# Vector engine order at the seam between the feed-forward phase and the second layer's first tiles

A Trainium2 kernel in raw Bass, reviewed for correctness before it was run.

## The reference

~~~python
import numpy as np
import jax
import jax.numpy as jnp
def _softmax(x, axis=-1):
    return jax.nn.softmax(x, axis=axis)
def _gelu(x):
    return jax.nn.gelu(x, approximate=True)
def _silu(x):
    return jax.nn.silu(x)
def _sigmoid(x):
    return jax.nn.sigmoid(x)
def _layernorm(x, axis=-1, eps=1e-05):
    m = jnp.mean(x, axis=axis, keepdims=True)
    v = jnp.var(x, axis=axis, keepdims=True)
    return (x - m) / jnp.sqrt(v + eps)
def _scatter_add(tgt, idx, src, axis=0):
    return tgt.at[idx].add(src)
def _segment_sum(src, seg, n):
    return jax.ops.segment_sum(src, seg, n)
kernel_name = 'mk_cond_seq_d2_seqx_r8_a4cafb'
def setup_inputs(seed: int=0):
    np.random.seed(seed)
    _w = jnp.asarray
    def _rec_inputs():
        import jax
        import jax.numpy as jnp
        _rk = jax.random.key(seed)
        x = 7.22e-05 + 1 * jax.random.normal(jax.random.fold_in(_rk, 1), (16, 128, 128), jnp.float32)
        _lenS = 128 - jax.random.randint(jax.random.fold_in(_rk, 7), (16,), 0, max(1, 128 // 4) + 1, jnp.int32)
        _lenS2 = 128 - jax.random.randint(jax.random.fold_in(_rk, 8), (16,), 0, max(1, 128 // 4) + 1, jnp.int32)
        cond_1024 = 0.0061147 + 1.02565 * jax.random.normal(jax.random.fold_in(_rk, 11), (16, 128), jnp.float32)
        return (x, cond_1024)
    x, cond_1024 = _rec_inputs()
    def _L0_cond_setup():
        import jax, jax.numpy as jnp
        import numpy as np
        D_MODEL = 128
        NHEAD = 16
        HEAD_DIM = D_MODEL // NHEAD
        D_FF = 512
        EPS = 1e-05
        def _layernorm(x):
            mu = jnp.mean(x, axis=-1, keepdims=True)
            var = jnp.var(x, axis=-1, keepdims=True)
            return (x - mu) * jax.lax.rsqrt(var + EPS)
        key = jax.random.key(seed)
        ks = jax.random.split(key, 16)
        B, N = (4, 256)
        s = 0.02
        inp = {'x': jax.random.normal(ks[0], (B, N, D_MODEL), jnp.float32), 'c': jax.random.normal(ks[1], (B, D_MODEL), jnp.float32), 'W_ada': jax.random.normal(ks[2], (D_MODEL, 6 * D_MODEL), jnp.float32) * s, 'b_ada': jnp.zeros((6 * D_MODEL,), jnp.float32), 'Wq': jax.random.normal(ks[3], (D_MODEL, D_MODEL), jnp.float32) * s, 'bq': jnp.zeros((D_MODEL,), jnp.float32), 'Wk': jax.random.normal(ks[4], (D_MODEL, D_MODEL), jnp.float32) * s, 'bk': jnp.zeros((D_MODEL,), jnp.float32), 'Wv': jax.random.normal(ks[5], (D_MODEL, D_MODEL), jnp.float32) * s, 'bv': jnp.zeros((D_MODEL,), jnp.float32), 'Wo': jax.random.normal(ks[6], (D_MODEL, D_MODEL), jnp.float32) * s, 'bo': jnp.zeros((D_MODEL,), jnp.float32), 'W1': jax.random.normal(ks[7], (D_MODEL, D_FF), jnp.float32) * s, 'b1': jnp.zeros((D_FF,), jnp.float32), 'W2': jax.random.normal(ks[8], (D_FF, D_MODEL), jnp.float32) * s, 'b2': jnp.zeros((D_MODEL,), jnp.float32)}
        return inp
    _L0_cond_all = _L0_cond_setup()
    _L0_cond_in = {k: v for k, v in _L0_cond_all.items() if k in ('W_ada', 'b_ada', 'Wq', 'bq', 'Wk', 'bk', 'Wv', 'bv', 'Wo', 'bo', 'W1', 'b1', 'W2', 'b2')}
    del _L0_cond_all
    def _L1_cond_setup():
        import jax, jax.numpy as jnp
        import numpy as np
        B, N, D = (2, 256, 128)
        H, HD = (16, 64)
        E, DD = (8, 512)
        EPS = 1e-05
        def _ln(x, g, b):
            m = jnp.mean(x, axis=-1, keepdims=True)
            v = jnp.var(x, axis=-1, keepdims=True)
            return (x - m) * jax.lax.rsqrt(v + EPS) * g + b
        key = jax.random.key(seed)
        ks = jax.random.split(key, 16)
        s = 0.02
        return {'x': jax.random.normal(ks[0], (B, N, D), jnp.float32), 't': jax.random.normal(ks[1], (B, 1, D), jnp.float32), 'W_ada': jax.random.normal(ks[2], (D, D), jnp.float32) * s, 'b_ada': jnp.zeros((D,), jnp.float32), 'ln1_g': jnp.ones((D,), jnp.float32), 'ln1_b': jnp.zeros((D,), jnp.float32), 'Wqkv': jax.random.normal(ks[3], (3 * H * HD, D), jnp.float32) * s, 'qn_g': jnp.ones((HD,), jnp.float32), 'qn_b': jnp.zeros((HD,), jnp.float32), 'kn_g': jnp.ones((HD,), jnp.float32), 'kn_b': jnp.zeros((HD,), jnp.float32), 'Wout': jax.random.normal(ks[4], (D, H * HD), jnp.float32) * s, 'mlp_g': jnp.ones((D,), jnp.float32), 'mlp_b': jnp.zeros((D,), jnp.float32), 'Wgate': jax.random.normal(ks[5], (E, D), jnp.float32) * s, 'fc1s': jax.random.normal(ks[6], (E, DD, D), jnp.float32) * s, 'b1s': jnp.zeros((E, DD), jnp.float32), 'fc2s': jax.random.normal(ks[7], (E, D, DD), jnp.float32) * s, 'b2s': jnp.zeros((E, D), jnp.float32)}
    _L1_cond_all = _L1_cond_setup()
    _L1_cond_in = {k: v for k, v in _L1_cond_all.items() if k in ('W_ada', 'b_ada', 'ln1_g', 'ln1_b', 'Wqkv', 'qn_g', 'qn_b', 'kn_g', 'kn_b', 'Wout', 'mlp_g', 'mlp_b', 'Wgate', 'fc1s', 'b1s', 'fc2s', 'b2s')}
    del _L1_cond_all
    return {'x': x, 'cond_1024': cond_1024, 'L0_cond_W_ada': _L0_cond_in['W_ada'], 'L0_cond_b_ada': _L0_cond_in['b_ada'], 'L0_cond_Wq': _L0_cond_in['Wq'], 'L0_cond_bq': _L0_cond_in['bq'], 'L0_cond_Wk': _L0_cond_in['Wk'], 'L0_cond_bk': _L0_cond_in['bk'], 'L0_cond_Wv': _L0_cond_in['Wv'], 'L0_cond_bv': _L0_cond_in['bv'], 'L0_cond_Wo': _L0_cond_in['Wo'], 'L0_cond_bo': _L0_cond_in['bo'], 'L0_cond_W1': _L0_cond_in['W1'], 'L0_cond_b1': _L0_cond_in['b1'], 'L0_cond_W2': _L0_cond_in['W2'], 'L0_cond_b2': _L0_cond_in['b2'], 'L1_cond_W_ada': _L1_cond_in['W_ada'], 'L1_cond_b_ada': _L1_cond_in['b_ada'], 'L1_cond_ln1_g': _L1_cond_in['ln1_g'], 'L1_cond_ln1_b': _L1_cond_in['ln1_b'], 'L1_cond_Wqkv': _L1_cond_in['Wqkv'], 'L1_cond_qn_g': _L1_cond_in['qn_g'], 'L1_cond_qn_b': _L1_cond_in['qn_b'], 'L1_cond_kn_g': _L1_cond_in['kn_g'], 'L1_cond_kn_b': _L1_cond_in['kn_b'], 'L1_cond_Wout': _L1_cond_in['Wout'], 'L1_cond_mlp_g': _L1_cond_in['mlp_g'], 'L1_cond_mlp_b': _L1_cond_in['mlp_b'], 'L1_cond_Wgate': _L1_cond_in['Wgate'], 'L1_cond_fc1s': _L1_cond_in['fc1s'], 'L1_cond_b1s': _L1_cond_in['b1s'], 'L1_cond_fc2s': _L1_cond_in['fc2s'], 'L1_cond_b2s': _L1_cond_in['b2s']}
def reference(x, cond_1024, L0_cond_W_ada, L0_cond_b_ada, L0_cond_Wq, L0_cond_bq, L0_cond_Wk, L0_cond_bk, L0_cond_Wv, L0_cond_bv, L0_cond_Wo, L0_cond_bo, L0_cond_W1, L0_cond_b1, L0_cond_W2, L0_cond_b2, L1_cond_W_ada, L1_cond_b_ada, L1_cond_ln1_g, L1_cond_ln1_b, L1_cond_Wqkv, L1_cond_qn_g, L1_cond_qn_b, L1_cond_kn_g, L1_cond_kn_b, L1_cond_Wout, L1_cond_mlp_g, L1_cond_mlp_b, L1_cond_Wgate, L1_cond_fc1s, L1_cond_b1s, L1_cond_fc2s, L1_cond_b2s):
    import jax
    import jax.numpy as jnp
    def _L0_cond_ref(x, c, W_ada, b_ada, Wq, bq, Wk, bk, Wv, bv, Wo, bo, W1, b1, W2, b2):
        import jax, jax.numpy as jnp
        import numpy as np
        D_MODEL = 128
        NHEAD = 16
        HEAD_DIM = D_MODEL // NHEAD
        D_FF = 512
        EPS = 1e-05
        def _layernorm(x):
            mu = jnp.mean(x, axis=-1, keepdims=True)
            var = jnp.var(x, axis=-1, keepdims=True)
            return (x - mu) * jax.lax.rsqrt(var + EPS)
        B, N, _ = x.shape
        ada = (c @ W_ada + b_ada)[:, None, :]
        shift1, scale1, gate1, shift2, scale2, gate2 = jnp.split(ada, 6, axis=-1)
        h = _layernorm(x) * (1.0 + scale1) + shift1
        Q = (h @ Wq + bq).reshape(B, N, NHEAD, HEAD_DIM)
        K = (h @ Wk + bk).reshape(B, N, NHEAD, HEAD_DIM)
        V = (h @ Wv + bv).reshape(B, N, NHEAD, HEAD_DIM)
        scores = jnp.einsum('bqhd,bkhd->bhqk', Q, K) / np.sqrt(HEAD_DIM).astype(np.float32)
        attn = jax.nn.softmax(scores, axis=-1)
        attn_out = jnp.einsum('bhqk,bkhd->bqhd', attn, V).reshape(B, N, D_MODEL)
        attn_out = attn_out @ Wo + bo
        x = x + gate1 * attn_out
        h = _layernorm(x) * (1.0 + scale2) + shift2
        ff = jax.nn.gelu(h @ W1 + b1, approximate=False) @ W2 + b2
        return x + gate2 * ff
    def _L1_cond_ref(x, t, W_ada, b_ada, ln1_g, ln1_b, Wqkv, qn_g, qn_b, kn_g, kn_b, Wout, mlp_g, mlp_b, Wgate, fc1s, b1s, fc2s, b2s):
        import jax, jax.numpy as jnp
        import numpy as np
        B, N, D = (2, 256, 128)
        H, HD = (16, 64)
        E, DD = (8, 512)
        EPS = 1e-05
        def _ln(x, g, b):
            m = jnp.mean(x, axis=-1, keepdims=True)
            v = jnp.var(x, axis=-1, keepdims=True)
            return (x - m) * jax.lax.rsqrt(v + EPS) * g + b
        b, n, d = x.shape
        shift = jax.nn.silu(t) @ W_ada.T + b_ada
        h = _ln(x, ln1_g, ln1_b) + shift
        qkv = (h @ Wqkv.T).reshape(b, n, 3, H, HD)
        q = _ln(qkv[:, :, 0].transpose(0, 2, 1, 3), qn_g, qn_b)
        k = _ln(qkv[:, :, 1].transpose(0, 2, 1, 3), kn_g, kn_b)
        v = qkv[:, :, 2].transpose(0, 2, 1, 3)
        scores = jnp.einsum('bhnd,bhmd->bhnm', q, k) / jnp.sqrt(jnp.float32(HD))
        attn = jax.nn.softmax(scores, axis=-1)
        o = jnp.einsum('bhnm,bhmd->bhnd', attn, v)
        o = o.transpose(0, 2, 1, 3).reshape(b, n, H * HD)
        x = x + o @ Wout.T
        tok = x.reshape(-1, d)
        bs = tok.shape[0]
        gate = jax.nn.softmax(tok @ Wgate.T, axis=-1)
        k_cap = bs // E
        vals, idx = jax.lax.top_k(gate.T, k_cap)
        idx_flat = idx.T.reshape(-1)
        w = vals.T
        g = _ln(tok[idx_flat], mlp_g, mlp_b).reshape(k_cap, E, d)
        y = jnp.einsum('ked,ehd->keh', g, fc1s) + b1s
        y = jax.nn.gelu(y, approximate=True)
        y = jnp.einsum('keh,edh->ked', y, fc2s) + b2s
        y = y * w[..., None]
        tok = tok.at[idx_flat].add(y.reshape(-1, d))
        return tok.reshape(x.shape)
    x = _L0_cond_ref(x, cond_1024, L0_cond_W_ada, L0_cond_b_ada, L0_cond_Wq, L0_cond_bq, L0_cond_Wk, L0_cond_bk, L0_cond_Wv, L0_cond_bv, L0_cond_Wo, L0_cond_bo, L0_cond_W1, L0_cond_b1, L0_cond_W2, L0_cond_b2)
    x = _L1_cond_ref(x, cond_1024[:, None, :], L1_cond_W_ada, L1_cond_b_ada, L1_cond_ln1_g, L1_cond_ln1_b, L1_cond_Wqkv, L1_cond_qn_g, L1_cond_qn_b, L1_cond_kn_g, L1_cond_kn_b, L1_cond_Wout, L1_cond_mlp_g, L1_cond_mlp_b, L1_cond_Wgate, L1_cond_fc1s, L1_cond_b1s, L1_cond_fc2s, L1_cond_b2s)
    return x
_drawn_inputs = setup_inputs
def setup_inputs(seed=0):
    import zlib
    import numpy as np
    out = dict(_drawn_inputs(seed))
    spreads = {'L0_cond_b_ada': (0.0, 0.564),
     'L0_cond_bq': (0.0, 0.8),
     'L0_cond_bk': (0.0, 0.8),
     'L0_cond_bv': (0.0, 0.8),
     'L0_cond_bo': (0.0, 0.336),
     'L0_cond_b1': (0.0, 0.8),
     'L0_cond_b2': (0.0, 0.319),
     'L1_cond_b_ada': (0.0, 0.546),
     'L1_cond_ln1_g': (1.0, 0.6),
     'L1_cond_ln1_b': (0.0, 0.528),
     'L1_cond_qn_g': (1.0, 0.6),
     'L1_cond_qn_b': (0.0, 0.8),
     'L1_cond_kn_g': (1.0, 0.6),
     'L1_cond_kn_b': (0.0, 0.8),
     'L1_cond_mlp_g': (1.0, 0.6),
     'L1_cond_mlp_b': (0.0, 0.8),
     'L1_cond_b1s': (0.0, 0.8),
     'L1_cond_b2s': (0.0, 0.467)}
    factors = {'L0_cond_Wq': 8.0,
     'L0_cond_Wk': 8.0,
     'L0_cond_Wv': 8.0,
     'L0_cond_Wo': 8.0,
     'L0_cond_W1': 4.095,
     'L0_cond_W2': 3.686,
     'L1_cond_W_ada': 2.762,
     'L1_cond_Wgate': 2.978,
     'L1_cond_fc1s': 5.719,
     'L1_cond_fc2s': 5.176}
    for name, (base, spread) in spreads.items():
        noise = np.random.default_rng([zlib.crc32(name.encode()), seed]).standard_normal(out[name].shape)
        drawn = base * np.exp(spread * noise) if base else spread * noise
        out[name] = jnp.asarray(drawn.astype(out[name].dtype))
    for name, factor in factors.items():
        out[name] = (out[name] * factor).astype(out[name].dtype)
    return out
~~~

## The kernel before

This version passed the check below.

Parts that the change does not touch are left out, as marked.

~~~python
from contextlib import ExitStack
import numpy as np
import concourse.bass as bass
from concourse import mybir
B, N, D = 16, 128, 128
H0, HD0 = 16, 8
F0, FC0 = 512, 4
H1, HD1 = 16, 64
HP = H1 // 2
E, DD, DC = 8, 512, 4
CAP = B * N // E
HALVES = CAP // 128
GH = 4
NG = H0 // GH
ROW = D + E
EPS = 1e-5
GATE_BITS = 30
DIGIT = 3
ROUNDS = GATE_BITS // DIGIT
NCAND = 2 ** DIGIT - 1
_WIDTHS = [("ident", 128), ("headmask", H0), ("same", 128), ("before", 128), ("emask", E),
           ("slots", CAP), ("base", 1), ("slotid", HALVES), ("unit", ROUNDS)]
# ... lines 23 to 26 left out
CONST_W = _at
_PW = [("b_ada", 6), ("bq", 1), ("bk", 1), ("bv", 1), ("bo", 1), ("b1", FC0), ("b2", 1), ("b_ada1", 1),
# ... lines 29 to 34 left out
PARAM_W = _at
def cond_seq_kernel(nc, x, const, bits, param, w_ada, wqkv0, wo, w1, w2, w_ada1, wqkv1, wout,
                    fc1, fc2, b2s, out, rows):
    f32, bf16, i32 = mybir.dt.float32, mybir.dt.bfloat16, mybir.dt.int32
    ALU, ACT, AX = mybir.AluOpType, mybir.ActivationFunctionType, mybir.AxisListType
    ctx = ExitStack()
    with ctx:
        def sb(name, shape, dt=f32):
            return ctx.enter_context(nc.sbuf_tensor(name, shape, dt))
        def sem(name):
            return ctx.enter_context(nc.semaphore(name))
        K = sb("K", [128, CONST_W])
        P = sb("P", [128, PARAM_W])
        BITS = sb("BITS", [128, ROUNDS * NCAND], i32)
# ... lines 49 to 74 left out
        X = sb("X", [128, B, D])
# ... lines 76 to 86 left out
        EX = sb("EX", [128, H0, 128])
# ... lines 88 to 108 left out
        QT = sb("QT", [128, HP, 128])
        KT = sb("KT", [128, HP, 128])
# ... lines 111 to 116 left out
        G = sb("G", [128, B, E])
        R = sb("R", [128, B, ROW])
# ... lines 119 to 126 left out
        GP = sb("GP", [128, B, E])
        GT = sb("GT", [128, 128])
# ... lines 129 to 141 left out
        CC = sb("CC", [128, 130])
# ... lines 143 to 145 left out
        CE = sb("CE", [128, E, 130], bf16)
# ... lines 147 to 150 left out
        GX = sb("GX", [128, E, HALVES, ROW])
        gT = sb("gT", [128, 2, CAP])
        yh = sb("yh", [128, 2, DC, CAP])
        Y = sb("Y", [128, E, HALVES, D])
        PS = ctx.enter_context(nc.psum_tensor("PS", [128, 8, 512], f32))
# ... lines 156 to 168 left out
        S = {n: sem(n) for n in names if n != "e_gx"}
# ... lines 170 to 176 left out
        SB = (2, 0)
# ... lines 178 to 202 left out
        def _(pe):
# ... lines 204 to 323 left out
            NB = B // 4
# ... lines 325 to 742 left out
        def _(dve):
            V = nc.vector
# ... lines 745 to 752 left out
            dve.wait_ge(pre_ada, 1)
            V.tensor_tensor(adaT[:, :, :], PS[:, 0, 0:6 * B].rearrange("p (j b) -> p j b", b=B),
                            p("b_ada").unsqueeze(2).to_broadcast([128, 6, B]), ALU.add).then_inc(pre_adab, 1)
            dve.wait_ge(pre_adab, 1)
            sc = adaT[:, :, :].rearrange("p (t j) b -> p t j b", t=2)[:, :, 1, :]
            V.tensor_scalar_add(sc, sc, 1.0).then_inc(pre_adab, 1)
            dve.wait_ge(pre_e, 1)
            V.tensor_scalar_add(sT2[:, :], sT[:, :], 1.0).then_inc(pre_e1, 1)
            dve.wait_ge(pre_e1, 1)
            V.reciprocal(sT2[:, :], sT2[:, :]).then_inc(pre_r, 1)
            dve.wait_ge(pre_r, 1)
            V.tensor_tensor(sT[:, :], p("cT"), sT2[:, :], ALU.mult).then_inc(pre_s, 1)
            dve.wait_ge(pre_sh, 1)
            V.tensor_scalar(shT[:, :], PS[:, 1, 0:B], p("b_ada1"), p("ln1_b"), ALU.add, ALU.add)\
                .then_inc(pre_shb, 1)
            dve.wait_ge(pre_shb, 1)
            dve.wait_ge(pre_adab, 2)
            V.tensor_copy(identb[:, :], ident).then_inc(pre_sel, 1)
            def step0(b, ln, front, attn, tail):
                m, n, t = b + 2, b + 1, b - 1
                if front:
                    dve.wait_ge(S["a_xT"], n * 1 + 1)
                    if later(n):
                        dve.wait_ge(S["a_vp"], n * 1)
                    V.tensor_scalar(hT[:, :], PS[:, 6, 0:128], adaT[:, 1, bass.ds(n, 1)],
                                    adaT[:, 0, bass.ds(n, 1)], ALU.mult, ALU.add).then_inc(S["a_hT"], 1)
                if front:
                    dve.wait_ge(S["a_qk"], n * 1 + 1)
                    if later(n):
                        dve.wait_ge(S["a_qm"], n * NG)
                    V.tensor_scalar_add(qT[:, :], PS[:, 5, 0:128], p("bq")).then_inc(S["a_qT"], 1)
                    if later(n):
                        dve.wait_ge(S["a_s"], n * NG)
                    V.tensor_scalar_add(kb[:, :], PS[:, 5, 128:256], p("bk")).then_inc(S["a_kb"], 1)
                if ln:
                    xb = X[:, m, :]
                    V.bn_stats(st[:, 0, :], xb).then_inc(S["a_st"], 1)
                    dve.wait_ge(S["a_st"], m * 1 + 1)
                    if later(m):
                        dve.wait_ge(S["a_ve"], m * 1)
                    V.memset(tick[:, :], 0.0)
                    V.bn_aggr(mv[:, 0, :], st[:, 0, :]).then_inc(S["a_mv"], 1)
                if tail:
                    dve.wait_ge(S["a_ot"], t * 1 + 1)
                    ot = bank(7).rearrange("p (h w) -> p h w", w=32)
                    V.reciprocal(rec0[:, :], ot[:, :, HD0]).then_inc(S["a_rec"], 1)
                    dve.wait_ge(S["a_rec"], t * 1 + 1)
                    V.tensor_tensor(o0[:, :, :], ot[:, :, 0:HD0],
                                    rec0[:, :].unsqueeze(2).to_broadcast([128, H0, HD0]), ALU.mult)\
                        .then_inc(S["a_o"], 1)
                    dve.wait_ge(S["a_oo"], t * 1 + 1)
                    V.tensor_scalar_add(o0T[:, :], PS[:, 7, 0:128], p("bv")).then_inc(S["a_o2"], 1)
                for g in range(NG):
                    if g == 1 and tail:
                        dve.wait_ge(S["a_wo"], t * 1 + 1)
                        V.tensor_scalar(aT[:, :], PS[:, 7, 128:256], p("bo"), adaT[:, 2, bass.ds(t, 1)],
                                        ALU.add, ALU.mult).then_inc(S["a_aT"], 1)
                    if g == 3 and ln:
                        dve.wait_ge(S["a_rs"], m * 1 + 1)
                        dve.wait_ge(S["a_mv"], m * 1 + 1)
                        if later(m):
                            dve.wait_ge(S["a_xT"], m * 1)
                        V.tensor_scalar(xn[:, :], xb, mv[:, 0, 0:1], rstd[:, 0:1], ALU.subtract, ALU.mult)\
                            .then_inc(S["a_xn"], 1)
                    if front:
                        if later(n):
                            dve.wait_ge(S["a_sT"], b * NG + g + 1)
                        dve.wait_ge(S["a_s"], n * NG + g + 1)
                        V.tensor_reduce(mneg[:, GH * g:GH * g + GH],
                                        bank(2 + g % 2).rearrange("p (h k) -> p h k", h=GH), AX.X, ALU.max,
                                        negate=True).then_inc(S["a_m"], 1)
                if tail:
                    dve.wait_ge(S["a_xo"], t * 1 + 1)
                    xt = X[:, t, :]
                    V.tensor_tensor(xt, PS[:, 7, 0:128], xt, ALU.add).then_inc(S["a_x1"], 1)
            dve.wait_ge(ld_x, 16)
            step0(-2, True, False, False, False)
            step0(-1, True, True, False, False)
            step0(0, True, True, True, False)
            step0(1, True, True, True, True)
            dve.wait_ge(ld_w1, 16)
            wqk = Wqkv1[:, 0:2 * H1 * HD1].rearrange("p (h d) -> p h d", d=HD1)
            V.tensor_reduce(wmean[:, :], wqk, AX.X, ALU.add).then_inc(pre_wm, 1)
            dve.wait_ge(pre_wm, 1)
            V.tensor_scalar_mul(wmean[:, :], wmean[:, :], 1.0 / HD1).then_inc(pre_wc, 1)
            dve.wait_ge(pre_wc, 1)
            for j in range(2):
                V.tensor_tensor(wqk[:, H1 * j:H1 * j + H1, :], wqk[:, H1 * j:H1 * j + H1, :],
                                wmean[:, H1 * j:H1 * j + H1].unsqueeze(2).to_broadcast([128, H1, HD1]),
                                ALU.subtract).then_inc(pre_wcs, 1)
            with dve.Fori(2, B - 2) as b:
                step0(b, True, True, True, True)
            NB = B // 4
            def stats_ff(n):
                dve.wait_ge(S["a_x1"], 4 * n + 4)
                for j in range(4):
                    ins = V.bn_stats(st[:, j, :], X[:, 4 * n + j, :])
                ins.then_inc(S["b_st"], 1)
                dve.wait_ge(S["b_st"], n + 1)
                if n:
                    dve.wait_ge(S["b_ve"], n)
                else:
                    dve.wait_ge(S["a_xn"], B)
                for j in range(4):
                    ins = V.bn_aggr(mv[:, j, :], st[:, j, :])
                ins.then_inc(S["b_mv"], 1)
            def norm_ff(n):
                dve.wait_ge(S["b_mv"], n + 1)
                dve.wait_ge(S["b_rs"], n + 1)
                if n >= 2:
                    dve.wait_ge(S["b_xT"], n - 1)
                for j in range(4):
                    ins = V.tensor_scalar(xnB[:, n % 2, j, :], X[:, 4 * n + j, :], mv[:, j, 0:1], rstd[:, j:j + 1],
                                          ALU.subtract, ALU.mult)
                ins.then_inc(S["b_xn"], 1)
            def shift_ff(n):
                dve.wait_ge(S["b_xT"], n + 1)
                if n >= 2:
                    dve.wait_ge(S["b_f1"], FC0 * (n - 1))
                for j in range(4):
                    t = 4 * n + j
                    ins = V.tensor_scalar(hB[:, n % 2, 128 * j:128 * j + 128], PS[:, 6, 128 * j:128 * j + 128],
                                          adaT[:, 4, t:t + 1], adaT[:, 3, t:t + 1], ALU.mult, ALU.add)
                ins.then_inc(S["b_hT"], 1)
            def gate_ff(n):
                dve.wait_ge(S["b_f2"], FC0 * (n + 1))
                if n:
                    dve.wait_ge(S["b_fT"], n)
                for j in range(4):
                    t = 4 * n + j
                    ins = V.tensor_scalar(fB[:, 128 * j:128 * j + 128], PS[:, 0, 128 * j:128 * j + 128], p("b2"),
                                          adaT[:, 5, t:t + 1], ALU.add, ALU.mult)
                ins.then_inc(S["b_f"], 1)
            def add_ff(n):
                dve.wait_ge(S["b_fT"], n + 1)
                xs = X[:, 4 * n:4 * n + 4, :].rearrange("p b d -> p (b d)")
                V.tensor_tensor(xs, bank(1), xs, ALU.add).then_inc(S["b_x2"], 1)
            def norm1(m):
                xb = X[:, m, :]
                V.bn_stats(st[:, 0, :], xb).then_inc(S["c_st"], 1)
                dve.wait_ge(S["c_st"], m * 1 + 1)
                if later(m):
                    dve.wait_ge(S["c_ve"], m * 1)
                V.memset(tick[:, :], 0.0)
                V.bn_aggr(mv[:, 0, :], st[:, 0, :]).then_inc(S["c_mv"], 1)
                dve.wait_ge(S["c_rs"], m * 1 + 1)
                dve.wait_ge(S["c_mv"], m * 1 + 1)
                if later(m):
                    dve.wait_ge(S["c_xT"], m * 1)
                V.tensor_scalar(xn[:, :], xb, mv[:, 0, 0:1], rstd[:, 0:1], ALU.subtract, ALU.mult)\
                    .then_inc(S["c_xn"], 1)
            def hidden1(m):
                dve.wait_ge(S["c_xT"], m * 1 + 1)
                if later(m):
                    dve.wait_ge(S["c_qk"], m * 4)
                    dve.wait_ge(S["c_hv"], m * 1)
                V.tensor_scalar(hT[:, :], PS[:, 3, 0:128], p("ln1_g"), shT[:, bass.ds(m, 1)],
                                ALU.mult, ALU.add).then_inc(S["c_hT"], 1)
            def reduce_sq(m, j):
                dve.wait_ge(S["c_sq"], m * 4 + j + 1)
                if later(m):
                    dve.wait_ge(S["c_sse"], m * 4 + j - 3)
                V.tensor_reduce(ss[:, j, :], sq[:, j % 2, :].rearrange("p (h d) -> p h d", d=HD1), AX.X, ALU.add)\
                    .then_inc(S["c_ss"], 1)
            def scale_qk(m, j):
                dve.wait_ge(S["c_rq"], m * 4 + j + 1)
                dve.wait_ge(S["c_qr"], m * 4 + j + 1)
                if later(m):
                    dve.wait_ge(S["c_T"], m * 4 + j - 3)
                V.tensor_tensor(qn[:, j, :].rearrange("p (h d) -> p h d", d=HD1),
                                qr[:, j, :].rearrange("p (h d) -> p h d", d=HD1),
                                rq[:, j, :].unsqueeze(2).to_broadcast([128, 8, HD1]), ALU.mult)\
                    .then_inc(S["c_qn"], 1)
            def maxima(n, g):
                dve.wait_ge(S["c_s"], n * NG + g + 1)
                if g == 0 and later(n):
                    dve.wait_ge(S["c_sT"], n * NG)
                V.tensor_reduce(mneg[:, GH * g:GH * g + GH],
                                bank(SB[g % 2]).rearrange("p (h k) -> p h k", h=GH), AX.X, ALU.max,
                                negate=True).then_inc(S["c_m"], 1)
            def keep_h(m):
                if later(m):
                    dve.wait_ge(S["c_vp"], m * 2)
                V.tensor_copy(hv[:, :], hT[:, :]).then_inc(S["c_hv"], 1)
            stats_ff(0)
            step0(B - 2, False, True, True, True)
            norm_ff(0)
            stats_ff(1)
            step0(B - 1, False, False, True, True)
            norm_ff(1)
            shift_ff(0)
            stats_ff(2)
            step0(B, False, False, False, True)
            shift_ff(1)
            norm_ff(2)
            stats_ff(3)
            norm_ff(3)
            gate_ff(0)
            shift_ff(2)
            add_ff(0)
            gate_ff(1)
            shift_ff(3)
            add_ff(1)
            norm1(0)
            hidden1(0)
            norm1(1)
            reduce_sq(0, 0)
            reduce_sq(0, 1)
            gate_ff(2)
            reduce_sq(0, 2)
            reduce_sq(0, 3)
            add_ff(2)
            V.tensor_copy(hv[:, :], hT[:, :]).then_inc(S["c_hv"], 1)
            hidden1(1)
            for j in range(4):
                scale_qk(0, j)
                reduce_sq(1, j)
            gate_ff(3)
            maxima(0, 0)
            maxima(0, 1)
            add_ff(3)
            maxima(0, 2)
            maxima(0, 3)
            for j in range(4):
                scale_qk(1, j)
            keep_h(1)
            def step1(b, front1, front2, attn, tail):
                m, n, t = b + 2, b + 1, b - 1
                def scale_o(g):
                    dve.wait_ge(S["c_pv"], b * NG + g + 1)
                    v = PS[:, 5 + g % 2, 0:GH * (HD1 + 1)].rearrange("p (h w) -> p h w", w=HD1 + 1)
                    V.reciprocal(rec1[:, GH * g:GH * g + GH], v[:, :, HD1]).then_inc(S["c_rec"], 1)
                    dve.wait_ge(S["c_rec"], b * NG + g + 1)
                    if later(b) and g == 0:
                        dve.wait_ge(S["c_oT"], b * 2)
                    heads = o1[:, 8 * (g // 2):8 * (g // 2) + 8, :].rearrange("p (i two) d -> p two i d", two=2)
                    V.tensor_tensor(heads[:, g % 2, :, :], v[:, :, 0:HD1],
                                    rec1[:, GH * g:GH * g + GH].unsqueeze(2).to_broadcast([128, GH, HD1]),
                                    ALU.mult).then_inc(S["c_o"], 1)
                if front1:
                    norm1(m)
                    hidden1(m)
                if attn:
                    scale_o(0)
                if front1:
                    reduce_sq(m, 0)
                if attn:
                    scale_o(1)
                if tail:
                    dve.wait_ge(S["c_wo"], t * 1 + 1)
                    if later(t):
                        dve.wait_ge(S["c_x3T"], t * 1)
                        dve.wait_ge(S["c_xg"], t * 1)
                        dve.wait_ge(S["c_xs"], t * 1)
                    V.tensor_tensor(x3[:, :], PS[:, 7, 0:128], X[:, t, :], ALU.add).then_inc(S["c_x3"], 1)
                if front1:
                    reduce_sq(m, 1)
                if tail:
                    dve.wait_ge(S["c_x3"], t * 1 + 1)
                    V.bn_stats(st3[:, :], x3[:, :]).then_inc(S["c_st3"], 1)
                    V.tensor_copy(X[:, t, :], x3[:, :]).then_inc(S["c_xs"], 1)
                    dve.wait_ge(S["c_st3"], t * 1 + 1)
                    if later(t):
                        dve.wait_ge(S["c_ve3"], t * 1)
                    V.memset(tick[:, :], 0.0)
                    V.bn_aggr(mv3[:, :], st3[:, :]).then_inc(S["c_mv3"], 1)
                if front1:
                    reduce_sq(m, 2)
                    reduce_sq(m, 3)
                if attn:
                    scale_o(2)
                if attn:
                    scale_o(3)
                if front2:
                    maxima(n, 0)
                    maxima(n, 1)
                if tail:
                    dve.wait_ge(S["c_mv3"], t * 1 + 1)
                    dve.wait_ge(S["c_rs3"], t * 1 + 1)
                    V.tensor_scalar(R[:, t, 0:D], x3[:, :], mv3[:, 0:1], rs3[:, :], ALU.subtract, ALU.mult)\
                        .then_inc(S["c_xg"], 1)
                if front2:
                    maxima(n, 2)
                    maxima(n, 3)
                if tail:
                    dve.wait_ge(S["c_g"], t * 1 + 1)
                    V.tensor_copy(G[:, t, :], PS[:, 7, 256:256 + E]).then_inc(S["c_gs"], 1)
                if front1:
                    for j in range(4):
                        scale_qk(m, j)
                    keep_h(m)
            step1(0, True, True, True, False)
            step1(1, True, True, True, True)
            with dve.Fori(2, B - 2) as b:
                step1(b, True, True, True, True)
            step1(B - 2, False, True, True, True)
            step1(B - 1, False, False, True, True)
            step1(B, False, False, False, True)
            dve.wait_ge(S["c_gs"], B)
            V.tensor_reduce(gm[:, :], G[:, :, :], AX.X, ALU.max).then_inc(S["d_gm"], 1)
            dve.wait_ge(S["d_gm"], 1)
            V.tensor_tensor(G[:, :, :], G[:, :, :], gm[:, :].unsqueeze(2).to_broadcast([128, B, E]), ALU.subtract)\
                .then_inc(S["d_gsub"], 1)
            dve.wait_ge(S["d_ge"], 1)
            V.tensor_reduce(gs[:, :], GP[:, :, :], AX.X, ALU.add).then_inc(S["d_gs"], 1)
            dve.wait_ge(S["d_gs"], 1)
            V.reciprocal(gr[:, :], gs[:, :]).then_inc(S["d_gr"], 1)
            dve.wait_ge(S["d_gr"], 1)
            V.tensor_tensor(GP[:, :, :], GP[:, :, :], gr[:, :].unsqueeze(2).to_broadcast([128, B, E]), ALU.mult)\
                .then_inc(S["d_gp"], 1)
            dve.wait_ge(S["d_gp"], 1)
            dve.wait_ge(S["c_xg"], B)
            V.tensor_copy(R[:, :, D:ROW], GP[:, :, :]).then_inc(S["d_gpr"], 1)
            dve.wait_ge(S["d_T"], 1)
            V.tensor_copy(GT[:, :], PS[:, 0, 0:128]).then_inc(S["d_GT"], 1)
            V.tensor_copy(sameb[:, :], k("same")).then_inc(S["d_same"], 1)
            V.memset(found[:, :], 0).then_inc(S["d_found"], 1)
            V.tensor_copy(cand[:, :], BITS[:, 0:NCAND]).then_inc(S["d_cand"], 1)
            dve.wait_ge(S["d_GT"], 1)
            def count():
                for j in range(NCAND):
                    ins = V.tensor_scalar(le[:, j, :], GT[:, :], cand[:, j:j + 1].bitcast(f32), 0.0, ALU.is_ge, ALU.add,
                                          accum_out=cnt[:, j:j + 1])
                ins.then_inc(S["d_cnt"], 1)
            def next_digit(i):
                dve.wait_ge(S["d_sum"], i + 1)
                V.tensor_scalar(sat[:, :], PS[:, 1, 0:NCAND], float(CAP), 0.0, ALU.is_ge, ALU.add,
                                accum_out=nsat[:, :]).then_inc(S["d_nsat"], 1)
                dve.wait_ge(S["d_nsat"], i + 1)
                V.tensor_scalar(digit[:, :], nsat[:, :], 1.0, k("unit")[:, bass.ds(i, 1)], ALU.mult, ALU.mult)\
                    .then_inc(S["d_digit"], 1)
                dve.wait_ge(S["d_digit"], i + 1)
            def add_digit(i):
                V.tensor_tensor(found[:, :], found[:, :], digit[:, :], ALU.bitwise_or).then_inc(S["d_found"], 1)
            dve.wait_ge(S["d_cand"], 1)
            count()
            with dve.Fori(1, ROUNDS) as i:
                next_digit(i - 1)
                dve.wait_ge(S["d_found"], i * 1)
                V.tensor_scalar(cand[:, :], BITS[:, bass.ds(i * NCAND, NCAND)], digit[:, :], found[:, :],
                                ALU.bitwise_or, ALU.bitwise_or).then_inc(S["d_cand"], 1)
                add_digit(i - 1)
                dve.wait_ge(S["d_cand"], i + 1)
                count()
            next_digit(ROUNDS - 1)
            dve.wait_ge(S["d_found"], ROUNDS)
            add_digit(ROUNDS - 1)
            dve.wait_ge(S["d_found"], ROUNDS + 1)
            thr = found[:, :].bitcast(f32)
            V.tensor_scalar(gtm[:, :], GT[:, :], thr, 0.0, ALU.is_gt, ALU.add, accum_out=ngt[:, :])\
                .then_inc(S["d_masks"], 1)
            V.tensor_scalar(eqm[:, :], GT[:, :], thr, 0.0, ALU.is_equal, ALU.add, accum_out=neq[:, :])\
                .then_inc(S["d_masks"], 1)
            dve.wait_ge(S["d_masks"], 2)
            V.tensor_tensor_scan(eqs[:, :], eqm[:, :], zero[:, :], 0.0, ALU.add, ALU.add).then_inc(S["d_scan"], 1)
            dve.wait_ge(S["d_sums"], 1)
            V.tensor_scalar(lim[:, 0:1], PS[:, 0, 0:1], -1.0, float(CAP), ALU.mult, ALU.add)\
                .then_inc(S["d_lim"], 1)
            dve.wait_ge(S["d_lim"], 1)
            V.tensor_tensor(lim[:, 1:2], lim[:, 0:1], PS[:, 0, 1:2], ALU.subtract).then_inc(S["d_lim"], 1)
            dve.wait_ge(S["d_lim"], 2)
            dve.wait_ge(S["d_scan"], 1)
            V.scalar_tensor_tensor(eqt[:, :], eqs[:, :], lim[:, 1:2], eqm[:, :], ALU.is_le, ALU.mult)\
                .then_inc(S["d_eqt"], 1)
            dve.wait_ge(S["d_eqt"], 1)
            V.tensor_tensor_scan(CC[:, 0:128], eqt[:, :], gtm[:, :], 0.0, ALU.add, ALU.add).then_inc(S["d_C"], 1)
            V.tensor_copy(CC[:, 129:130], k("base"))
            dve.wait_ge(S["d_off"], 1)
            V.tensor_copy(CC[:, 128:129], PS[:, 2, 0:1]).then_inc(S["d_offs"], 1)
            dve.wait_ge(S["d_offs"], 1)
            V.tensor_tensor(hiS[:, :], CC[:, 128:129], CC[:, 127:128], ALU.add).then_inc(S["d_hi"], 1)
            V.tensor_tensor(CE[:, :, :], CC[:, :].unsqueeze(1).to_broadcast([128, E, 130]),
                            k("emask").unsqueeze(2).to_broadcast([128, E, 130]), ALU.mult).then_inc(S["d_CE"], 1)
            dve.wait_ge(S["d_hi"], 1)
            V.tensor_scalar(inA[:, :], k("slots"), hiS[:, :], None, ALU.is_lt).then_inc(S["d_inA"], 1)
            dve.wait_ge(S["d_inA"], 1)
            V.scalar_tensor_tensor(inC[:, :], k("slots"), CC[:, 128:129], inA[:, :], ALU.is_ge, ALU.mult)\
                .then_inc(S["d_inC"], 1)
            done = 0
            for h in range(HALVES):
                dve.wait_ge(S["d_row"], h + 1)
                for j, (a, z) in enumerate(((0, 3), (3, 6), (6, 8))):
                    v = PS[:, 2 + 3 * h + j, 0:130 * (z - a)].rearrange("p (e w) -> p e w", w=130)
                    V.tensor_scalar(rr[:, h, a:z], v[:, :, 128], -1.0, k("slotid")[:, h:h + 1], ALU.mult, ALU.add)\
                        .then_inc(S["d_rr"], 1)
                    done += 1
                    dve.wait_ge(S["d_rr"], done)
                    ins = V.tensor_tensor(le[:, a:z, :], v[:, :, 0:128],
                                          rr[:, h, a:z].unsqueeze(2).to_broadcast([128, z - a, 128]), ALU.is_le)
                    ins.then_inc(S["d_scan"], 1)
                dve.wait_ge(S["d_scan"], 1 + 3 * (h + 1))
                V.tensor_reduce(nle[:, h, :], le[:, :, :], AX.X, ALU.add).then_inc(S["d_nle"], 1)
                dve.wait_ge(S["d_nle"], h + 1)
                for j, (a, z) in enumerate(((0, 3), (3, 6), (6, 8))):
                    v = PS[:, 2 + 3 * h + j, 0:130 * (z - a)].rearrange("p (e w) -> p e w", w=130)
                    ins = V.tensor_tensor(idx[:, h, a:z], v[:, :, 129], nle[:, h, a:z], ALU.add)
                ins.then_inc(S["d_le"], 1)
            def gained(e):
                dve.wait_ge(S["e_T"], e + 1)
                if e >= 2:
                    dve.wait_ge(S["e_f1"], DC // 2 * (e - 1))
                V.tensor_scalar(gT[:, e % 2, :], PS[:, 0, 0:CAP], p("mlp_g"), p("mlp_b"), ALU.mult, ALU.add)\
                    .then_inc(S["e_gT"], 1)
            def weigh(e):
                dve.wait_ge(S["e_f2"], e + 1)
                for h in range(HALVES):
                    V.tensor_scalar_mul(Y[:, e, h, :], PS[:, 5 + e % 2, 128 * h:128 * h + 128],
                                        GX[:, e, h, D + e:D + e + 1]).then_inc(S["e_y"], 1)
            gained(0)
            for e in range(E):
                if e + 1 < E:
                    gained(e + 1)
                if e:
                    weigh(e - 1)
            weigh(E - 1)
        @block.gpsimd
        def _(pool):
            Q = nc.gpsimd
# ... lines 1171 to 1260 left out
def kernel(**inputs):
# ... lines 1262 to 1282 left out
    bits = np.tile((unit[:, None] * (1 + np.arange(NCAND))[None, :]).reshape(1, -1).astype(np.int32), (128, 1))
# ... lines 1284 to 1309 left out
    args = [nc.dram_tensor("in_" + n, v.shape, mybir.dt.from_np(v.dtype), kind="ExternalInput").ap()
            for n, v in arrays.items()]
    out = nc.dram_tensor("out", (B, N, D), mybir.dt.float32, kind="ExternalOutput").ap()
    rows = nc.dram_tensor("rows", (B * N, ROW), mybir.dt.float32).ap()
# ... lines 1314 to 1317 left out
~~~

## The change

The change fills idle Vector-engine time where the first layer's feed-forward blocks hand over to the second layer. The first layer norm of the second layer, `norm1(0)`, moves up to just after the residual add that produces its rows, and `hidden1(0)` moves to just after `shift_ff(3)`. ScalarE and TensorE can then begin tile 0 while blocks 1 to 3 are still in the feed-forward. The query/key scaling of tile 0 also runs one step ahead of the sum-of-squares reductions of tile 1, so the engine waits less on ScalarE.

~~~diff
--- before.py
+++ after.py
@@ -949,13 +949,13 @@
             norm_ff(3)
             gate_ff(0)
             shift_ff(2)
             add_ff(0)
+            norm1(0)
             gate_ff(1)
             shift_ff(3)
+            hidden1(0)
             add_ff(1)
-            norm1(0)
-            hidden1(0)
             norm1(1)
             reduce_sq(0, 0)
             reduce_sq(0, 1)
             gate_ff(2)
@@ -963,11 +963,16 @@
             reduce_sq(0, 3)
             add_ff(2)
             V.tensor_copy(hv[:, :], hT[:, :]).then_inc(S["c_hv"], 1)
             hidden1(1)
-            for j in range(4):
-                scale_qk(0, j)
-                reduce_sq(1, j)
+            scale_qk(0, 0)
+            scale_qk(0, 1)
+            reduce_sq(1, 0)
+            scale_qk(0, 2)
+            reduce_sq(1, 1)
+            scale_qk(0, 3)
+            reduce_sq(1, 2)
+            reduce_sq(1, 3)
             gate_ff(3)
             maxima(0, 0)
             maxima(0, 1)
             add_ff(3)
~~~

## The check

The check is the build for the chip, then a run in the instruction-level simulator with its race detector on. The run must end, and the outputs must be finite and agree with the reference within bounds. The ways it can end:

A. it passes
B. a data race: two accesses to the same memory (SBUF, PSUM or DRAM) that nothing orders, a PSUM bank conflict among them
C. a semaphore race: a wait that different increments can meet, or an increment or clear that is not ordered with a wait and can change what the wait sees
D. deadlock or hang: instructions wait on each other for ever, whether the build finds the cycle, the simulator stops, or the run times out
E. NaN or inf turns up in an output or on the way
F. wrong values: finite, but they differ from the reference by more than the check allows
G. a read of memory that was never written or still holds another tile's data, or an access out of bounds
H. the build refuses the kernel: no space, an operand or instruction that the hardware rules do not allow, or a check of the builder such as low-precision accumulation
I. the chip stops the program with an error

## The review, before the run

Only the Vector queue is reordered. No increment or wait value changes, so semaphore totals stay as they were. What can break is an ordering that the old sequence supplied by position, or a cycle with another engine's program order.

**X between `add_ff(0)` and `norm1(0)` (least trusted).** `add_ff(0)` ends with `V.tensor_tensor(xs, bank(1), xs, ALU.add).then_inc(S["b_x2"], 1)` and writes X tiles 0 to 3. The next Vector instruction is now `V.bn_stats(st[:, 0, :], xb)` with `xb = X[:, 0, :]`. `norm1` has no wait before its `bn_stats`, and its two `later(m)` waits come afterwards and do not apply at m = 0. Nothing in the Vector queue waits for `b_x2` to reach 1.

In the old order, `gate_ff(1)`, `shift_ff(3)` and `add_ff(1)` stood between. `add_ff(1)` waits for `b_fT >= 2`. TensorE can only write block 1's transpose into bank 1 once `add_ff(0)` has finished reading it. That wait therefore implied `b_x2 >= 1`, and `norm1(0)` was ordered through TensorE. The move removes this edge. The last feed-forward wait left ahead of the read is `add_ff(0)`'s own `b_fT >= 1`, which precedes the write.

Being in one queue is not enough. The Trainium skill's "VectorE: DVE Perf Modes" says the drain between Vector instructions does not make a same-engine read-after-write safe without a semaphore. The kernel follows that rule throughout: `stats_ff` waits on `a_x1` before reading X, `norm1` waits on `c_st` before `bn_aggr` and on `c_mv` before using `mv`, and `scale_o` waits on `c_rec`. A detector modelling this rule reports the write of X[:, 0:4, :] against the read of X[:, 0, :].

The later read of X by the `xn` instruction is safe, because `c_mv >= 1` implies everything earlier on this queue is complete. `norm1(1)` still follows `add_ff(1)`, so its read of X[:, 1, :] is covered by `b_fT >= 2`.

**`st`, `mv`, `rstd`.**
- `norm_ff(3)` waited for `b_mv >= 4`, so `st` is free for the new `bn_stats`.
- `norm_ff(3)` waited for `b_rs >= 4`, so GpSimd has finished with `mv`.
- `norm_ff(3)`'s own reads of `mv` are over before the `bn_aggr`, because `c_st >= 1` follows them in the queue. `stats_ff(1)` after `norm_ff(0)` uses the same pattern.
- GpSimd's rewrite of `rstd` should wait on `c_mv`, which also comes after `norm_ff(3)`. Safe.

**`xn`, `hT`, bank 3.** The first layer's transposes and projections finished many waits ago. `hidden1(0)` still waits for `c_xT >= 1`, and still follows `shift_ff(3)`. Ordering the write to bank 3 is for TensorE, and is not shown.

**Deadlock.** `norm1(0)` now blocks on `c_rs >= 1` before `gate_ff(1)` and `shift_ff(3)`. That hangs if GpSimd places this rstd behind work that needs `b_hT >= 4`. It also hangs if GpSimd's earlier work needs TensorE to pass the `b_fT` transpose of block 1. Those queues are omitted, so some risk remains. Even then the unordered read is issued before the blocking wait.

**`scale_qk` and `reduce_sq`.** All four `reduce_sq(0, j)` still come first, so `c_ss` reaches 4. `sq` has two slots. Two scalings run before `reduce_sq(1, 0)`, and each later scaling has one more reduction ahead of it. ScalarE can hold `sq(1, 0)` and `sq(1, 1)` without any reduction, so a one-step lag fits. `reduce_sq(1, j)` waits for `c_sse >= j + 1`, as before. `qn`, `qr`, `ss` and `sq` are separate buffers. Safe.

**Shapes, dtypes, numerics, uninitialised memory.** No instruction's operands change. If execution is strictly sequential the values are the same, so wrong values, NaN and a build refusal are unlikely.

Chances: A 9%, B 77%, C 1%, D 9%, E 1%, F 2%, G 0.5%, H 0.3%, I 0.2%.

Forecast: B.

## The result

The version failed with a data race.

~~~text
RaceCondition: Single-core race (core 0)
READ(X) without proper synchronization with prior op WRITE(X) which is DVE instruction #339, but this READ is only synchronized with DVE instructions through #334.
Prior Instruction I-2693 : DVE TensorTensor wait:S[b_fT]>=1 out=[dt.float32@X_set:[[2048, 128], [1, 512]]] in=[dt.float32@PS_set+512:[[4096, 128], [1, 512]], dt.float32@X_set:[[2048, 128], [1, 512]]] op=AluOpType.add  update:S[b_x2]++1
Current Instruction I-2694 : DVE BNStats out=[dt.float32@st_set:[[24, 128], [1, 6]]] in=[dt.float32@X_set:[[2048, 128], [1, 128]]]  update:S[c_st]++1
~~~

## The repair

A later version passed the same check. Against the failing version:

~~~diff
--- before.py
+++ after.py
@@ -944,18 +944,19 @@
             stats_ff(2)
             step0(B, False, False, False, True)
             shift_ff(1)
             norm_ff(2)
             stats_ff(3)
             norm_ff(3)
             gate_ff(0)
             shift_ff(2)
             add_ff(0)
+            dve.wait_ge(S["b_x2"], 1)
             norm1(0)
             gate_ff(1)
             shift_ff(3)
             hidden1(0)
             add_ff(1)
             norm1(1)
             reduce_sq(0, 0)
             reduce_sq(0, 1)
             gate_ff(2)
~~~

## Why

**The fault.** The move put `norm1(0)` directly after `add_ff(0)`. The last instruction of `add_ff(0)` is `V.tensor_tensor(xs, bank(1), xs, ALU.add).then_inc(S["b_x2"], 1)`, with `xs` covering X tiles 0 to 3. The first instruction of `norm1(0)` is `V.bn_stats(st[:, 0, :], xb)`, with `xb = X[:, 0, :]`. No wait stands between the two, and nothing in the Vector code shown waits for `b_x2`.

**How the message follows.**
- The writer is I-2693, a TensorTensor that writes `[[2048, 128], [1, 512]]` of X. That is four tiles of 128 elements from offset 0.
- The reader is I-2694, a BNStats over `[[2048, 128], [1, 128]]`. That is tile 0, so it lies wholly inside the write.
- The printed reader carries no wait. The writer's own `wait:S[b_fT]>=1` is met before it runs and says nothing about its result.
- The checker therefore finds the read ordered only through Vector instruction #334, while the write is #339.

The five-step gap can be counted if waits take no number. With `add_ff(0)` as #339, the four instructions of `shift_ff(2)` are #335 to #338, and the last instruction of `gate_ff(0)`, which raises `b_f`, is #334. That fits a chain from `b_f` through the TensorE transpose to `b_fT >= 1`. The TensorE lines are omitted, so this reading is an inference from the count.

**Why the earlier version passed.** It had no explicit wait on `b_x2` before `norm1(0)` either. However, `gate_ff(1)`, `shift_ff(3)` and `add_ff(1)` ran first, each with waits on other engines. The likeliest edge is `add_ff(1)`'s wait for `b_fT >= 2`. The transpose it waits for lands in bank 1, which `add_ff(0)` must first have read. The omitted TensorE code would have to confirm which wait carried the ordering.

**The repair.** One line is added: `dve.wait_ge(S["b_x2"], 1)` before `norm1(0)`. In the code shown only `add_ff` raises `b_x2`. At that point only `add_ff(0)` has been issued, so the value 1 can only mean that its write has completed. This is a cure rather than a way to quiet the check, because the Vector engine now waits for completion of the very instruction whose result it reads. Since the write covers tiles 0 to 3, the same wait also covers the later read of tile 1 in `norm1(1)`.

**What has nothing to do with it.** The early `hidden1(0)` and the new interleaving of `scale_qk` and `reduce_sq` are the same in the failing and the passing version. The early place of `norm1(0)` is what exposed the read, but it too stays in the passing version. The passing run also shows that blocking on `c_rs >= 1` before `gate_ff(1)` does not deadlock.

**What is not settled.** The evidence does not say whether the values would have been wrong without the wait, since the run stopped at the race. Moving both `norm1(0)` and `hidden1(0)` back after `add_ff(1)`, while keeping the new interleaving of `scale_qk` and `reduce_sq`, should also restore order (not run). Moving `norm1(0)` alone would put it behind `hidden1(0)`, whose wait for `c_xT` appears to depend on the `xn` that `norm1(0)` writes.

## On a chip

The order is not guaranteed on a chip: the Trainium skill's "VectorE: DVE Perf Modes" reports stale reads on trn2 between consecutive Vector instructions with no semaphore. Its tile measurement concerns the tail of the previous write, whereas this read takes the first 128 of 512 written elements, so nothing shown establishes that this particular pair would return stale data.

## The review in hindsight

The review forecast B and named the exact pair: `add_ff(0)` writing X tiles 0 to 3 and the `bn_stats` of `norm1(0)` reading tile 0. The deciding step was asking what had ordered that read before the move. It saw that "`norm1` has no wait before its `bn_stats`" and that the intervening `add_ff(1)` had brought a wait with it. It then refused to count position in one queue as ordering, and checked this against the kernel's own habit of waiting on `a_x1`, `c_st` and `c_mv`.

One step was stated more firmly than the printed code allows, the lost edge: "That wait therefore implied `b_x2 >= 1`, and `norm1(0)` was ordered through TensorE." The TensorE lines are not printed, so this was an inference written as a fact. Nothing in the result contradicts it, and the count above points the same way: if `b_fT >= 1` reaches back to the end of `gate_ff(0)`, then `b_fT >= 2` should reach back to the end of `gate_ff(1)`, which follows `add_ff(0)` in the queue. It does not affect the forecast, because all of those waits moved behind the read. The 9% for deadlock was reasonable on the code shown, and the repaired run closed it.

## What to carry to other kernels

When a consumer is moved closer to its producer on the same engine, look for the wait that used to lie between them, even one written for another buffer. It may have been the only proof that the producer had completed. On the Vector engine, queue order does not make a read after a write safe. If the producer already raises a semaphore, as `add_ff` raises `b_x2`, wait on that semaphore at the new place, for a value that it cannot reach before that producer has completed.
